# Routing-to-expert handover split into a token pass and a gate pass, with reordered logits, exponentials, low-weight preparation and an early Silu

A Trainium2 kernel in raw Bass, reviewed for correctness before it was run.

## The reference

~~~python
import numpy as np
import jax
import jax.numpy as jnp
def _softmax(x, axis=-1):
    return jax.nn.softmax(x, axis=axis)
def _gelu(x):
    return jax.nn.gelu(x, approximate=True)
def _silu(x):
    return jax.nn.silu(x)
def _sigmoid(x):
    return jax.nn.sigmoid(x)
def _layernorm(x, axis=-1, eps=1e-05):
    m = jnp.mean(x, axis=axis, keepdims=True)
    v = jnp.var(x, axis=axis, keepdims=True)
    return (x - m) / jnp.sqrt(v + eps)
def _scatter_add(tgt, idx, src, axis=0):
    return tgt.at[idx].add(src)
def _segment_sum(src, seg, n):
    return jax.ops.segment_sum(src, seg, n)
kernel_name = 'mk_adaln_ffn_d1_seqx_r4_a2b83c'
def setup_inputs(seed: int=0):
    np.random.seed(seed)
    _w = jnp.asarray
    def _rec_inputs():
        import jax
        import jax.numpy as jnp
        _rk = jax.random.key(seed)
        x = -7.109e-05 + 0.9999 * jax.random.normal(jax.random.fold_in(_rk, 1), (32, 64, 512), jnp.float32)
        _lenS = 64 - jax.random.randint(jax.random.fold_in(_rk, 7), (32,), 0, max(1, 64 // 4) + 1, jnp.int32)
        _lenS2 = 64 - jax.random.randint(jax.random.fold_in(_rk, 8), (32,), 0, max(1, 64 // 4) + 1, jnp.int32)
        itok_B_1_198 = jax.random.randint(jax.random.fold_in(_rk, 11), (32,), 1, 199, jnp.int32)
        return (x, itok_B_1_198)
    x, itok_B_1_198 = _rec_inputs()
    def _L0_cond_setup():
        import jax, jax.numpy as jnp
        import numpy as np
        B, C, T = (128, 64, 512)
        S, D = (200, 64)
        key = jax.random.key(seed)
        k1, k2, k3 = jax.random.split(key, 3)
        x = jax.random.normal(k1, (B, C, T), dtype=jnp.float32)
        conditions = jax.random.randint(k2, (B,), 0, S, dtype=jnp.int64)
        weights = jax.random.normal(k3, (S, C, D), dtype=jnp.float32) / jnp.sqrt(jnp.float32(C))
        return {'x': x, 'conditions': conditions, 'weights': weights}
    _L0_cond_all = _L0_cond_setup()
    _L0_cond_in = {k: v for k, v in _L0_cond_all.items() if k in ('weights',)}
    del _L0_cond_all
    def _L0_ffn_setup():
        import jax, jax.numpy as jnp
        import numpy as np
        E = 8
        CAPACITY_FACTOR = 1.25
        B, T, H, I = (4, 256, 512, 352)
        key = jax.random.key(seed)
        k0, k1, k2, k3, k4 = jax.random.split(key, 5)
        x = jax.random.normal(k0, (B, T, H), jnp.float32)
        Wr = jax.random.normal(k1, (E, H), jnp.float32) * 0.02
        Wg = jax.random.normal(k2, (E, I, H), jnp.float32) * 0.02
        Wu = jax.random.normal(k3, (E, I, H), jnp.float32) * 0.02
        Wd = jax.random.normal(k4, (E, H, I), jnp.float32) * 0.02
        return {'x': x, 'Wr': Wr, 'Wg': Wg, 'Wu': Wu, 'Wd': Wd}
    _L0_ffn_all = _L0_ffn_setup()
    _L0_ffn_in = {k: v for k, v in _L0_ffn_all.items() if k in ('Wr', 'Wg', 'Wu', 'Wd')}
    del _L0_ffn_all
    return {'x': x, 'itok_B_1_198': itok_B_1_198, 'L0_cond_weights': _L0_cond_in['weights'], 'L0_ffn_Wr': _L0_ffn_in['Wr'], 'L0_ffn_Wg': _L0_ffn_in['Wg'], 'L0_ffn_Wu': _L0_ffn_in['Wu'], 'L0_ffn_Wd': _L0_ffn_in['Wd']}
def reference(x, itok_B_1_198, L0_cond_weights, L0_ffn_Wr, L0_ffn_Wg, L0_ffn_Wu, L0_ffn_Wd):
    import jax
    import jax.numpy as jnp
    def _L0_cond_ref(x, conditions, weights):
        import jax, jax.numpy as jnp
        import numpy as np
        B, C, T = (128, 64, 512)
        S, D = (200, 64)
        w = weights[conditions]
        return jnp.einsum('bct,bcd->bdt', x, w)
    def _L0_ffn_ref(x, Wr, Wg, Wu, Wd):
        import jax, jax.numpy as jnp
        import numpy as np
        E = 8
        CAPACITY_FACTOR = 1.25
        B, T, H, I = (4, 256, 512, 352)
        Bb, Tt, Hh = x.shape
        N = Bb * Tt
        cap = max(1, int(CAPACITY_FACTOR * (N * 2 / E)))
        xf = x.reshape(N, Hh)
        logits = jnp.einsum('nh,eh->ne', xf, Wr)
        gate = jax.nn.softmax(logits, axis=-1)
        top2_val, top2_idx = jax.lax.top_k(gate, 2)
        flat_idx = jnp.concatenate([top2_idx[:, 0], top2_idx[:, 1]])
        flat_val = jnp.concatenate([top2_val[:, 0], top2_val[:, 1]])
        onehot = jax.nn.one_hot(flat_idx, E, dtype=jnp.int32)
        rank = (jnp.cumsum(onehot, axis=0) * onehot).sum(-1)
        keep = rank <= cap
        w_assign = jnp.where(keep, flat_val, 0.0)
        tok = jnp.tile(jnp.arange(N), 2)
        comb = jnp.zeros((N, E), x.dtype).at[tok, flat_idx].add(w_assign)
        g = jax.nn.silu(jnp.einsum('nh,eih->eni', xf, Wg))
        u = jnp.einsum('nh,eih->eni', xf, Wu)
        out_e = jnp.einsum('eni,ehi->enh', g * u, Wd)
        y = jnp.einsum('ne,enh->nh', comb, out_e)
        return y.reshape(Bb, Tt, Hh)
    x = x + _L0_ffn_ref(_L0_cond_ref(x, itok_B_1_198, L0_cond_weights), L0_ffn_Wr, L0_ffn_Wg, L0_ffn_Wu, L0_ffn_Wd)
    return x
_drawn_inputs = setup_inputs
def setup_inputs(seed=0):
    import zlib
    import numpy as np
    out = dict(_drawn_inputs(seed))
    spreads = {}
    factors = {'L0_cond_weights': 4.589,
     'L0_ffn_Wr': 5.386,
     'L0_ffn_Wg': 4.656,
     'L0_ffn_Wu': 4.544,
     'L0_ffn_Wd': 4.542}
    for name, (base, spread) in spreads.items():
        noise = np.random.default_rng([zlib.crc32(name.encode()), seed]).standard_normal(out[name].shape)
        drawn = base * np.exp(spread * noise) if base else spread * noise
        out[name] = jnp.asarray(drawn.astype(out[name].dtype))
    for name, factor in factors.items():
        out[name] = (out[name] * factor).astype(out[name].dtype)
    return out
~~~

## The kernel before

This version passed the check below.

~~~python
from contextlib import ExitStack
import concourse.bass as bass
from concourse import mybir
B, C, D, H = 32, 64, 64, 512
N = B * D
S = 200
E, I = 8, 352
TOP = 2
CAP = int(1.25 * (N * TOP / E))
P = 128
Q = 32
TT = N // P
KH = H // P
KI = (I + P - 1) // P
IP = KI * P
IR = I - (KI - 1) * P
TPE = CAP // P
NT = E * TPE
A = TOP * TT
FAR = 100000
UNIT = [(k * 2 * I, (k + 1) * 2 * I) for k in range(KH)] + [(KH * 2 * I, KH * 2 * I + KI * H)]
NU = len(UNIT)
DOWN = UNIT[-1][0]
WC = UNIT[-1][1]
XR = 4
GR = 4
NG = TT // GR
QTY = 3
POOL_PICKS = 14
PASS = 2 * TPE
FIRST = TPE + 1
AHEAD = 4
PASSES = (NT - FIRST) // PASS
F32 = mybir.dt.float32
F32R = mybir.dt.float32r
BF16 = mybir.dt.bfloat16
I32 = mybir.dt.int32
U32 = mybir.dt.uint32
U16 = mybir.dt.uint16
ALU = mybir.AluOpType
ACT = mybir.ActivationFunctionType
AX = mybir.AxisListType.X
def build(nc, x, xT, cond, wcond, wr, wg, wu, wd, out):
    xf_dram = nc.dram_tensor("xf_dram", (N, H), F32, kind="Internal").ap()
    ctx = ExitStack()
    with ctx:
        def sb(name, shape, dt=F32):
            return ctx.enter_context(nc.sbuf_tensor(name, shape, dt))
        def pb(name):
            return ctx.enter_context(nc.psum_tensor(name, [P, 512], F32))
        def sem(name):
            return ctx.enter_context(nc.semaphore(name))
        ident = sb("ident", [P, P])
        upper = sb("upper", [P, P], BF16)
        ones = sb("ones", [P, P], BF16)
        iota_e = sb("iota_e", [P, E])
        iota_p = sb("iota_p", [P, P])
        iota_t = sb("iota_t", [P, NT])
        row_in_c = sb("row_in_c", [P, 1])
        token1 = sb("token1", [P, TOP, TT])
        spare = sb("spare", [P, NT])
        carry = sb("carry", [P, E, A])
        zeros = sb("zeros", [P, H])
        condb = sb("condb", [P, TT], I32)
        cidx = sb("cidx", [P, TT], U32)
        wc_sb = sb("wc_sb", [P, TT, D])
        wbd = sb("wbd", [P, TT, 2 * D])
        wr_sb = sb("wr_sb", [P, KH, Q])
        x_sb = sb("x_sb", [P, TT, H])
        xf_sb = sb("xf_sb", [P, XR, H])
        xrT = sb("xrT", [P, NG, GR * P])
        xr = sb("xr", [P, TT, E])
        lg = sb("lg", [P, TT, E])
        mx = sb("mx", [P, TT])
        ex = sb("ex", [P, TT, E])
        sm = sb("sm", [P, TT])
        gate = sb("gate", [P, TT, E])
        v8 = sb("v8", [P, TT, 8])
        i8 = sb("i8", [P, TT, 8], U32)
        choice = sb("choice", [P, TOP, TT])
        val = sb("val", [P, TOP, TT])
        oh = sb("oh", [P, E, A], BF16)
        run = sb("run", [P, E, A])
        more = sb("more", [1, E], U16)
        rk = sb("rk", [P, E, A])
        r1 = sb("r1", [P, A])
        over = sb("over", [P, A])
        slot_f = sb("slot_f", [P, A])
        slot = sb("slot", [P, A], I32)
        slot_i = sb("slot_i", [P, 2, A], I32)
        slot_tp = sb("slot_tp", [P, 2, A])
        gate_hi = sb("gate_hi", [P, A], F32R)
        gate_lo = sb("gate_lo", [P, A], F32R)
        got = sb("got", [P, QTY, NT])
        empty = sb("empty", [P, NT])
        src_row = sb("src_row", [P, NT], U32)
        dst_row = sb("dst_row", [P, NT], U32)
        w_slot = sb("w_slot", [P, NT])
        raw = sb("raw", [P, WC])
        whi = sb("whi", [P, 2, WC], F32R)
        wlo = sb("wlo", [P, 2, WC], F32R)
        tiles = sb("tiles", [P, NG * KH * GR * P])
        xg = tiles[:, 0:TPE * H].rearrange("p (t h) -> p t h", h=H)
        y_sb = tiles[:, TPE * H:2 * TPE * H].rearrange("p (t h) -> p t h", h=H)
        xT_sb = tiles[:, :].rearrange("p (g k c) -> p g k c", g=NG, k=KH)
        pick_t = tiles[:, 0:A * NT].rearrange("p (a t) -> p a t", t=NT)
        pick_p = whi[:, 1, 0:A * P].rearrange("p (a q) -> p a q", q=P)
        what = wlo[:, 1, 0:A * QTY * NT].rearrange("p (a v t) -> p a v t", v=QTY, t=NT)
        xhi = sb("xhi", [P, 2, H], F32R)
        xlo = sb("xlo", [P, 2, H], F32R)
        g_sb = sb("g_sb", [P, I])
        h_sb = sb("h_sb", [P, IP])
        hhi = sb("hhi", [P, IP], F32R)
        hlo = sb("hlo", [P, IP], F32R)
        bank = [pb(f"bank{n}") for n in range(8)]
        ps_xf = bank[0:2]
        ps_xr, ps_lg = (bank[2], bank[3]), (bank[4], bank[7])
        ps_xrT = (bank[5], bank[6], bank[0], bank[1])
        ps_rank, ps_slot = bank[5], bank[6]
        ps_gate, ps_up, ps_hT, ps_xT, ps_y = bank[5], bank[6], bank[7], bank[2], bank[0]
        consts = sem("consts")
        CONSTS = 15
        cond_in = sem("cond_in")
        cidx_ok = sem("cidx_ok")
        wr_clear = sem("wr_clear")
        wr_in = sem("wr_in")
        zeros_ok = sem("zeros_ok")
        wc_in = [sem(f"wc_in{n}") for n in range(NG)]
        xT_in = [sem(f"xT_in{n}") for n in range(NG)]
        x_in = [sem(f"x_in{n}") for n in range(XR)]
        wbd_ok = sem("wbd_ok")
        xf_ps = sem("xf_ps")
        xf_ok = sem("xf_ok")
        xf_out = [sem(f"xf_out{n}") for n in range(XR)]
        xrT_ps = sem("xrT_ps")
        xrT_ok = sem("xrT_ok")
        xr_ps = sem("xr_ps")
        xr_ok = sem("xr_ok")
        lg_ps = sem("lg_ps")
        sub_ok = sem("sub_ok")
        ex_ok = sem("ex_ok")
        route = sem("route")
        oh_ok = sem("oh_ok")
        wbd_clear = sem("wbd_clear")
        rank_ps = sem("rank_ps")
        more_ok = sem("more_ok")
        slot_ok = sem("slot_ok")
        pool_pick_ok = sem("pool_pick_ok")
        pick_ok = sem("pick_ok")
        slot_ps = sem("slot_ps")
        lists_ok = sem("lists_ok")
        out_init = sem("out_init")
        raw_in = [sem(f"raw_in{u}") for u in range(NU)]
        pad_ok = sem("pad_ok")
        whi_ok = sem("whi_ok")
        wlo0_ok = sem("wlo0_ok")
        wlo_ok = sem("wlo_ok")
        xg_in = [sem(f"xg_in{n}") for n in range(TPE)]
        xT_ps = sem("xT_ps")
        xhi_ok = sem("xhi_ok")
        xlo_ok = sem("xlo_ok")
        gu_ps = sem("gu_ps")
        silu_ok = sem("silu_ok")
        h_ok = sem("h_ok")
        hT_ps = sem("hT_ps")
        hhi_ok = sem("hhi_ok")
        hlo_ok = sem("hlo_ok")
        y_ps = sem("y_ps")
        y_ok = sem("y_ok")
        y_out = [sem(f"y_out{n}") for n in range(TPE)]
        block = ctx.enter_context(nc.Block())
        x_t = x.rearrange("(j p) h -> p j h", p=P)
        xf_t = xf_dram.rearrange("(j p) h -> p j h", p=P)
        out_t = out[0:N, :].rearrange("(j p) h -> p j h", p=P)
        def over_tokens(eng, step):
            for s in range(XR):
                step(s, s)
            with eng.Fori(1, TT // XR) as i:
                for s in range(XR):
                    step(i * XR + s, s)
        def over_slots(eng, step):
            for s in range(FIRST):
                step(0, s)
            with eng.Fori(0, PASSES) as i:
                for s in range(FIRST, FIRST + PASS):
                    step(i, s)
            for s in range(FIRST, NT - PASS * PASSES):
                step(PASSES, s)
        def tile(i, s):
            return i * PASS + s
        def expert(i, s):
            return i * (PASS // TPE) + s // TPE
        def known(i, s):
            return i * PASS + s if isinstance(i, int) else FIRST
        @block.sync
        def _(sp):
            for half in range(2):
                sp.dma_start(condb[half * C:(half + 1) * C, :],
                             cond[half:half + 1, :].broadcast_to([C, TT])).then_inc(cond_in, 16)
            xT_v = xT.rearrange("(k p) c -> p k c", p=P)
            def load_xT(g):
                sp.dma_start(xT_sb[:, g, :, :],
                             xT_v[:, :, g * GR * P:(g + 1) * GR * P]).then_inc(xT_in[g], 16)
            load_xT(0)
            sp.wait_ge(wr_clear, 1)
            sp.dma_start(wr_sb[:, :, 0:E], wr.rearrange("(k p) e -> p k e", p=P)).then_inc(wr_in, 16)
            for g in range(1, NG):
                load_xT(g)
            def load_x(n, s):
                if not isinstance(n, int):
                    sp.wait_ge(x_in[s], (n - s) // XR * 16)
                sp.dma_start(x_sb[:, bass.ds(n, 1), :], x_t[:, bass.ds(n, 1), :]).then_inc(x_in[s], 16)
            def load_unit(e, u):
                a, b = UNIT[u]
                if u < KH:
                    for w, o in ((wg, a), (wu, a + I)):
                        sp.dma_start(raw[:, o:o + I], w[bass.ds(e, 1), u * P:(u + 1) * P, :]
                                     .rearrange("o p i -> (o p) i")).then_inc(raw_in[u], 16)
                else:
                    full = (KI - 1) * P
                    sp.dma_start(raw[:, a:a + (KI - 1) * H].rearrange("p (c h) -> p c h", c=KI - 1),
                                 wd[bass.ds(e, 1), 0:full, :]
                                 .rearrange("o (c p) h -> p (o c) h", p=P)).then_inc(raw_in[u], 16)
                    sp.dma_start(raw[0:IR, a + (KI - 1) * H:b], wd[bass.ds(e, 1), full:I, :]
                                 .rearrange("o p h -> (o p) h")).then_inc(raw_in[u], 16)
            over_tokens(sp, load_x)
            sp.wait_ge(pad_ok, 1)
            for u in range(NU):
                load_unit(0, u)
            for u in range(NU):
                sp.wait_ge(wlo0_ok, u + 1)
                load_unit(1, u)
            for t in range(AHEAD):
                sp.wait_ge(xg_in[t], 16)
            sp.wait_ge(zeros_ok, 1)
            for s in range(XR):
                sp.wait_ge(x_in[s], 16 * (TT // XR))
            for q in range(TT // XR):
                sp.dma_start(out_t[:, q * XR:(q + 1) * XR, :],
                             x_sb[:, q * XR:(q + 1) * XR, :]).then_inc(out_init, 16)
            for t in range(TPE):
                sp.dma_start(out[N + t * P:N + (t + 1) * P, :], zeros[:, :]).then_inc(out_init, 16)
            with sp.Fori(2, E) as e:
                for u in range(NU):
                    sp.wait_ge(wlo_ok, (e - 2) * NU + u + 1)
                    load_unit(e, u)
        @block.gpsimd
        def _(pool):
            for half in range(2):
                nc.gpsimd.iota(row_in_c[half * C:(half + 1) * C, :], [[0, 1]], base=0,
                               channel_multiplier=1,
                               allow_small_or_imprecise_dtypes=True).then_inc(consts, 1)
                pool.wait_ge(consts, half + 1)
            nc.gpsimd.memset(raw[96:P, DOWN + (KI - 1) * H:WC], 0.0).then_inc(pad_ok, 1)
            pool.wait_ge(pad_ok, 1)
            nc.gpsimd.memset(ident[:, :], 0.0).then_inc(consts, 1)
            pool.wait_ge(consts, 3)
            nc.gpsimd.affine_select(out=ident[:, :], in_=ident[:, :], compare_op=ALU.not_equal,
                                    fill=1.0, base=0, pattern=[[-1, P]],
                                    channel_multiplier=1).then_inc(consts, 1)
            pool.wait_ge(cidx_ok, 1)
            for j in range(TT):
                nc.gpsimd.indirect_dma_start(
                    out=wc_sb[:, j, :], out_offset=None, in_=wcond[:, :],
                    in_offset=bass.IndirectOffsetOnAxis(ap=cidx[:, j:j + 1], axis=0),
                ).then_inc(wc_in[j // GR], 16)
            nc.gpsimd.memset(upper[:, :], 1.0).then_inc(consts, 1)
            nc.gpsimd.memset(carry[:, :, :], 1.0).then_inc(consts, 1)
            pool.wait_ge(consts, 6)
            nc.gpsimd.affine_select(out=upper[:, :], in_=upper[:, :], compare_op=ALU.is_ge,
                                    fill=0.0, base=0, pattern=[[1, P]],
                                    channel_multiplier=-1).then_inc(consts, 1)
            nc.gpsimd.memset(carry[:, :, 0:1], 0.0).then_inc(consts, 1)
            nc.gpsimd.memset(ones[:, :], 1.0).then_inc(consts, 1)
            nc.gpsimd.memset(zeros[:, :], 0.0).then_inc(zeros_ok, 1)
            nc.gpsimd.memset(h_sb[:, I:IP], 0.0).then_inc(consts, 1)
            for t, pattern, base, step in (
                    (iota_e[:, :], [[1, E]], 0, 0), (iota_p[:, :], [[1, P]], 0, 0),
                    (iota_t[:, :], [[1, NT]], 0, 0), (token1[:, :, :], [[0, TOP], [P, TT]], 1, 1),
                    (spare[:, :], [[0, E], [P, TPE]], N + 1, 1)):
                nc.gpsimd.iota(t, pattern, base=base, channel_multiplier=step,
                               allow_small_or_imprecise_dtypes=True).then_inc(consts, 1)
            pool.wait_ge(slot_ok, 1)
            for n in range(A - POOL_PICKS, A):
                nc.gpsimd.tensor_scalar(pick_p[:, n, :], iota_p[:, :], slot_tp[:, 1, n:n + 1], None,
                                        ALU.is_equal).then_inc(pool_pick_ok, 1)
            pool.wait_ge(lists_ok, 3)
            for s in range(XR):
                pool.wait_ge(xf_out[s], 16 * (TT // XR))
            def gather(n):
                if n >= TPE:
                    pool.wait_ge(xT_ps, n - TPE + 1)
                nc.gpsimd.indirect_dma_start(
                    out=xg[:, n % TPE, :], out_offset=None, in_=xf_dram[:, :],
                    in_offset=bass.IndirectOffsetOnAxis(ap=src_row[:, n:n + 1], axis=0),
                ).then_inc(xg_in[n % TPE], 16)
            def scatter(n):
                if n % TPE == 0 and n > 0:
                    for q in range(TPE):
                        pool.wait_ge(y_out[q], 16 * (n // TPE))
                pool.wait_ge(y_ok, n + 1)
                nc.gpsimd.indirect_dma_start(
                    out=out[:, :], in_=y_sb[:, n % TPE, :], in_offset=None,
                    out_offset=bass.IndirectOffsetOnAxis(ap=dst_row[:, n:n + 1], axis=0),
                    compute_op=ALU.add,
                ).then_inc(y_out[n % TPE], 16)
            for n in range(AHEAD):
                gather(n)
            pool.wait_ge(out_init, 16 * (TT // XR + TPE))
            for n in range(NT):
                if n + AHEAD < NT:
                    gather(n + AHEAD)
                scatter(n)
            for t in range(TPE):
                pool.wait_ge(y_out[t], 16 * E)
        @block.scalar
        def _(act):
            def xf_store(n, s):
                act.wait_ge(xf_ok, n + 1)
                act.dma_start(xf_t[:, bass.ds(n, 1), :], xf_sb[:, s:s + 1, :]).then_inc(xf_out[s], 16)
            def xf_copy(n, s):
                act.wait_ge(xf_ps, n + 1)
                if not isinstance(n, int):
                    act.wait_ge(xf_out[s], (n - s) // XR * 16)
                nc.scalar.activation(xf_sb[:, s, :], ps_xf[s % 2][:, :], ACT.Copy).then_inc(xf_ok, 1)
                if not isinstance(n, int) or n > 0:
                    xf_store(n - 1, (s - 1) % XR)
            def exps(g):
                act.wait_ge(sub_ok, g + 1)
                js = slice(g * GR, (g + 1) * GR)
                nc.scalar.activation(ex[:, js, :], lg[:, js, :], ACT.Exp).then_inc(ex_ok, 1)
            def exps_and_copy(n, s):
                if isinstance(n, int):
                    exps(n)
                xf_copy(n, s)
            over_tokens(act, exps_and_copy)
            xf_store(TT - 1, (TT - 1) % XR)
            def w_high(u, e_in_pair, count):
                a, b = UNIT[u]
                act.wait_ge(raw_in[u], count)
                nc.scalar.activation(whi[:, e_in_pair, a:b], raw[:, a:b], ACT.Copy).then_inc(whi_ok, 1)
            for u in range(NU):
                w_high(u, 0, 32)
            def x_high(i, s):
                act.wait_ge(xT_ps, tile(i, s) + 1)
                nc.scalar.activation(xhi[:, s % 2, :], ps_xT[:, :], ACT.Copy).then_inc(xhi_ok, 1)
            def y_scale(i, s):
                act.wait_ge(y_ps, tile(i, s) + 1)
                if known(i, s) >= TPE:
                    act.wait_ge(y_out[s % TPE], expert(i, s) * 16)
                nc.scalar.activation(y_sb[:, s % TPE, :], ps_y[:, :], ACT.Copy,
                                     scale=w_slot[:, bass.ds(tile(i, s), 1)]).then_inc(y_ok, 1)
            def step(i, s):
                if known(i, s) < NT - 1:
                    x_high(i, s + 1)
                act.wait_ge(gu_ps, tile(i, s) + 1)
                nc.scalar.activation(g_sb[:, :], ps_gate[:, 0:I], ACT.Silu).then_inc(silu_ok, 1)
                if 1 <= known(i, s) <= NT - TPE:
                    w_high((s - 1) % NU, ((s - 1) // NU + 1) % 2, (expert(i, s - 1) + 2) * 32)
                if known(i, s) > 0:
                    y_scale(i, s - 1)
                act.wait_ge(hT_ps, tile(i, s) + 1)
                nc.scalar.activation(hhi[:, :], ps_hT[:, 0:IP], ACT.Copy).then_inc(hhi_ok, 1)
            act.wait_ge(lists_ok, 3)
            x_high(0, 0)
            over_slots(act, step)
            y_scale(PASSES, NT - 1 - PASS * PASSES)
        @block.vector
        def _(dve):
            nc.vector.memset(wr_sb[:, :, :], 0.0).then_inc(wr_clear, 1)
            dve.wait_ge(cond_in, 32)
            dve.wait_ge(consts, 2)
            nc.vector.tensor_scalar(cidx[:, :], condb[:, :], float(C), row_in_c[:, :], ALU.mult,
                                    ALU.add).then_inc(cidx_ok, 1)
            nc.vector.memset(wbd[:, :, :], 0.0).then_inc(wbd_clear, 1)
            dve.wait_ge(wbd_clear, 1)
            def diagonal(g):
                js = slice(g * GR, (g + 1) * GR)
                dve.wait_ge(wc_in[g], 16 * GR)
                for half in range(2):
                    rows = slice(half * C, (half + 1) * C)
                    nc.vector.tensor_copy(wbd[rows, js, half * D:(half + 1) * D],
                                          wc_sb[rows, js, :]).then_inc(wbd_ok, 1)
            chain = [0]
            def link(ins):
                chain[0] += 1
                ins.then_inc(route, 1)
                dve.wait_ge(route, chain[0])
            def group_gates(g):
                js = slice(g * GR, (g + 1) * GR)
                wide = [P, GR, E]
                dve.wait_ge(lg_ps, g + 1)
                lg_v = ps_lg[g % 2][:, g * GR * E:(g + 1) * GR * E].rearrange("p (j e) -> p j e", e=E)
                link(nc.vector.reduce_max(mx[:, js], lg_v, AX))
                nc.vector.tensor_tensor(lg[:, js, :], lg_v, mx[:, js].unsqueeze(2).broadcast_to(wide),
                                        ALU.subtract).then_inc(sub_ok, 1)
                dve.wait_ge(ex_ok, g + 1)
                link(nc.vector.reduce_sum(sm[:, js], ex[:, js, :], AX))
                link(nc.vector.reciprocal(sm[:, js], sm[:, js]))
                link(nc.vector.tensor_tensor(gate[:, js, :], ex[:, js, :],
                                             sm[:, js].unsqueeze(2).broadcast_to(wide), ALU.mult))
                for j in range(g * GR, (g + 1) * GR):
                    last = nc.vector.max(v8[:, j, :], gate[:, j, :])
                link(last)
                for j in range(g * GR, (g + 1) * GR):
                    last = nc.vector.max_index(i8[:, j, :], v8[:, j, :], gate[:, j, :])
                link(last)
            def xrT_copy(g):
                dve.wait_ge(xrT_ps, g + 1)
                nc.vector.tensor_copy(xrT[:, g, :], ps_xrT[g][:, :]).then_inc(xrT_ok, 1)
            def xr_sum(g):
                dve.wait_ge(xr_ps, g + 1)
                js = slice(g * GR, (g + 1) * GR)
                nc.vector.reduce_sum(xr[:, js, :], ps_xr[g % 2][:, :]
                                     .rearrange("p (j k c) -> p j c k", j=GR, k=KH)[:, :, 0:E, :],
                                     AX).then_inc(xr_ok, 1)
            for g in range(NG + 1):
                if g < NG:
                    xrT_copy(g)
                if g >= 1:
                    xr_sum(g - 1)
            for g in range(NG + 1):
                if g < NG:
                    diagonal(g)
                if g >= 1:
                    group_gates(g - 1)
            dve.wait_ge(consts, CONSTS)
            nc.vector.tensor_copy(choice[:, :, :], i8[:, :, 0:TOP].rearrange("p j c -> p c j"))
            link(nc.vector.tensor_copy(val[:, :, :], v8[:, :, 0:TOP].rearrange("p j c -> p c j")))
            ch = choice[:, :, :].rearrange("p c j -> p (c j)")
            nc.vector.tensor_tensor(oh[:, :, :], iota_e[:, :].unsqueeze(2).broadcast_to([P, E, A]),
                                    ch.unsqueeze(1).broadcast_to([P, E, A]),
                                    ALU.is_equal).then_inc(oh_ok, 1)
            gates = val[:, :, :].rearrange("p c j -> p (c j)")
            link(nc.vector.tensor_copy(gate_hi[:, :], gates))
            link(nc.vector.tensor_tensor(gate_lo[:, :], gates, gate_hi[:, :].bitcast(F32), ALU.subtract))
            dve.wait_ge(rank_ps, 1)
            EA = E * A
            within, total = ps_rank[:, 0:EA], ps_rank[:, EA:2 * EA]
            def flat(t):
                return t[:, :, :].rearrange("p e a -> p (e a)")
            link(nc.vector.tensor_tensor_scan(flat(run), flat(carry), total, 0.0, ALU.mult, ALU.add))
            nc.vector.tensor_scalar(more[:, :].unsqueeze(2), run[0:1, :, A - 1:A], -float((TPE - 1) * P),
                                    0.0, ALU.add, ALU.max).then_inc(more_ok, 1)
            dve.wait_ge(more_ok, 1)
            link(nc.vector.tensor_tensor(flat(run), flat(run), total, ALU.subtract))
            link(nc.vector.tensor_tensor(flat(rk), flat(run), within, ALU.add))
            link(nc.vector.tensor_tensor(flat(rk), flat(rk), flat(oh), ALU.mult))
            link(nc.vector.reduce_sum(r1[:, :], rk[:, :, :].rearrange("p e a -> p a e"), AX))
            nc.vector.tensor_scalar(over[:, :], r1[:, :], float(CAP), float(FAR), ALU.is_gt, ALU.mult)
            link(nc.vector.scalar_tensor_tensor(slot_f[:, :], ch, float(CAP), r1[:, :], ALU.mult, ALU.add))
            link(nc.vector.scalar_tensor_tensor(slot[:, :], over[:, :], -1.0, slot_f[:, :], ALU.add, ALU.add))
            nc.vector.tensor_scalar(slot_i[:, 0, :], slot[:, :], 7, None, ALU.arith_shift_right)
            link(nc.vector.tensor_scalar(slot_i[:, 1, :], slot[:, :], P - 1, None, ALU.bitwise_and))
            nc.vector.tensor_copy(slot_tp[:, :, :], slot_i[:, :, :]).then_inc(slot_ok, 1)
            dve.wait_ge(slot_ok, 1)
            toks = token1[:, :, :].rearrange("p c j -> p (c j)")
            AQ = A // 4
            for q in range(4):
                a = slice(q * AQ, (q + 1) * AQ)
                wide = [P, AQ, NT]
                link(nc.vector.tensor_tensor(
                    pick_t[:, a, :], iota_t[:, :].unsqueeze(1).broadcast_to(wide),
                    slot_tp[:, 0, a].unsqueeze(2).broadcast_to(wide), ALU.is_equal))
                for v, t in enumerate((toks, gate_hi[:, :].bitcast(F32), gate_lo[:, :].bitcast(F32))):
                    last = nc.vector.tensor_tensor(what[:, a, v, :], pick_t[:, a, :],
                                                   t[:, a].unsqueeze(2).broadcast_to(wide), ALU.mult)
                b = slice(q * AQ, min((q + 1) * AQ, A - POOL_PICKS))
                if b.start < b.stop:
                    last = nc.vector.tensor_tensor(
                        pick_p[:, b, :], iota_p[:, :].unsqueeze(1).broadcast_to([P, b.stop - b.start, P]),
                        slot_tp[:, 1, b].unsqueeze(2).broadcast_to([P, b.stop - b.start, P]), ALU.is_equal)
                last.then_inc(pick_ok, 1)
            dve.wait_ge(slot_ps, 1)
            link(nc.vector.tensor_copy(got[:, :, :], ps_slot[:, 0:QTY * NT]
                                       .rearrange("p (v t) -> p v t", v=QTY)))
            nc.vector.tensor_scalar(src_row[:, :], got[:, 0, :], -1.0, 0.0, ALU.add,
                                    ALU.max).then_inc(lists_ok, 1)
            link(nc.vector.scalar_tensor_tensor(empty[:, :], got[:, 0, :], 0.0, spare[:, :],
                                                ALU.is_equal, ALU.mult))
            nc.vector.scalar_tensor_tensor(dst_row[:, :], got[:, 0, :], -1.0, empty[:, :], ALU.add,
                                           ALU.add).then_inc(lists_ok, 1)
            nc.vector.tensor_tensor(w_slot[:, :], got[:, 1, :], got[:, 2, :], ALU.add).then_inc(lists_ok, 1)
            for u, (a, b) in enumerate(UNIT):
                dve.wait_ge(whi_ok, u + 1)
                nc.vector.tensor_tensor(wlo[:, 0, a:b], raw[:, a:b], whi[:, 0, a:b].bitcast(F32),
                                        ALU.subtract).then_inc(wlo0_ok, 1)
            def x_low(i, s):
                dve.wait_ge(xhi_ok, tile(i, s) + 1)
                nc.vector.tensor_tensor(xlo[:, s % 2, :], ps_xT[:, :], xhi[:, s % 2, :].bitcast(F32),
                                        ALU.subtract).then_inc(xlo_ok, 1)
            def step(i, s):
                if known(i, s) < NT - 1:
                    x_low(i, s + 1)
                dve.wait_ge(silu_ok, tile(i, s) + 1)
                nc.vector.tensor_tensor(h_sb[:, 0:I], g_sb[:, :], ps_up[:, 0:I], ALU.mult).then_inc(h_ok, 1)
                if 1 <= known(i, s) <= NT - TPE:
                    a, b = UNIT[(s - 1) % NU]
                    half = ((s - 1) // NU + 1) % 2
                    dve.wait_ge(whi_ok, tile(i, s) + NU)
                    nc.vector.tensor_tensor(wlo[:, half, a:b], raw[:, a:b], whi[:, half, a:b].bitcast(F32),
                                            ALU.subtract).then_inc(wlo_ok, 1)
                dve.wait_ge(hhi_ok, tile(i, s) + 1)
                nc.vector.tensor_tensor(hlo[:, :], ps_hT[:, 0:IP], hhi[:, :].bitcast(F32),
                                        ALU.subtract).then_inc(hlo_ok, 1)
            x_low(0, 0)
            over_slots(dve, step)
        @block.tensor
        def _(pe):
            def router(g):
                pe.wait_ge(xT_in[g], 16)
                for k in range(KH):
                    last = nc.tensor.matmul(ps_xrT[g][k * Q:(k + 1) * Q, :], wr_sb[:, k, :],
                                            xT_sb[:, g, k, :], start=True, stop=True)
                last.then_inc(xrT_ps, 1)
            def turn(g):
                pe.wait_ge(xrT_ok, g + 1)
                if g >= 2:
                    pe.wait_ge(xr_ok, g - 1)
                for j in range(GR):
                    last = nc.tensor.transpose(ps_xr[g % 2][:, j * P:(j + 1) * P],
                                               xrT[:, g, j * P:(j + 1) * P], ident[:, :])
                last.then_inc(xr_ps, 1)
            def logits(g):
                pe.wait_ge(xr_ok, g + 1)
                pe.wait_ge(wbd_ok, 2 * (g + 1))
                if g >= 2:
                    pe.wait_ge(sub_ok, g - 1)
                for j in range(g * GR, (g + 1) * GR):
                    last = nc.tensor.matmul(ps_lg[g % 2][:, j * E:(j + 1) * E], wbd[:, j, :], xr[:, j, :],
                                            start=True, stop=True)
                last.then_inc(lg_ps, 1)
            def condition(j):
                pe.wait_ge(x_in[j % XR], 16 * (j // XR + 1))
                if j >= 2:
                    pe.wait_ge(xf_ok, j - 1)
                nc.tensor.matmul(ps_xf[j % 2][:, :], wbd[:, j, :], x_sb[:, j, :],
                                 start=True, stop=True).then_inc(xf_ps, 1)
            pe.wait_ge(wr_in, 16)
            pe.wait_ge(consts, 4)
            for g in range(NG + 1):
                if g < NG:
                    router(g)
                if g >= 1:
                    turn(g - 1)
            BEFORE_RANKS, BEFORE_SLOTS = 7, TT
            for g in range(NG):
                logits(g)
                condition(g)
            for j in range(NG, BEFORE_RANKS):
                condition(j)
            pe.wait_ge(consts, CONSTS)
            pe.wait_ge(oh_ok, 1)
            o = oh[:, :, :].rearrange("p e a -> p (e a)")
            nc.tensor.matmul(ps_rank[:, 0:E * A], upper[:, :], o, start=True, stop=True)
            nc.tensor.matmul(ps_rank[:, E * A:2 * E * A], ones[:, :], o,
                             start=True, stop=True).then_inc(rank_ps, 1)
            for j in range(BEFORE_RANKS, BEFORE_SLOTS):
                condition(j)
            for a in range(A):
                if a % (A // 4) == 0:
                    pe.wait_ge(pick_ok, a // (A // 4) + 1)
                if a >= A - POOL_PICKS:
                    pe.wait_ge(pool_pick_ok, a - (A - POOL_PICKS) + 1)
                last = nc.tensor.matmul(ps_slot[:, 0:QTY * NT], pick_p[:, a, :],
                                        what[:, a, :, :].rearrange("p v t -> p (v t)"),
                                        start=(a == 0), stop=(a == A - 1))
            last.then_inc(slot_ps, 1)
            for j in range(BEFORE_SLOTS, TT):
                condition(j)
            def x_turn(i, s):
                pe.wait_ge(xg_in[s % TPE], (expert(i, s) + 1) * 16)
                if known(i, s) > 0:
                    pe.wait_ge(xlo_ok, tile(i, s))
                for k in range(KH):
                    last = nc.tensor.transpose(ps_xT[:, k * P:(k + 1) * P],
                                               xg[:, s % TPE, k * P:(k + 1) * P], ident[:, :])
                last.then_inc(xT_ps, 1)
            def gate_up(s, ks):
                half = (s // TPE) % 2
                for k in ks:
                    g, u = k * 2 * I, k * 2 * I + I
                    c = slice(k * P, (k + 1) * P)
                    for q, (left, right) in enumerate(((xhi, whi), (xhi, wlo), (xlo, whi))):
                        for ps, o in ((ps_gate, g), (ps_up, u)):
                            last = nc.tensor.matmul(ps[:, 0:I], left[:, s % 2, c], right[:, half, o:o + I],
                                                    start=(k == 0 and q == 0), stop=(k == KH - 1 and q == 2))
                if KH - 1 in ks:
                    last.then_inc(gu_ps, 1)
            def in_last_tile(i, s):
                if s % TPE == TPE - 1:
                    return pe.value_load(more[0:1, bass.ds(expert(i, s), 1)])
            def down(i, s):
                half = (s // TPE) % 2
                left_over = in_last_tile(i, s)
                pe.wait_ge(hlo_ok, tile(i, s) + 1)
                if s % TPE == 0 and known(i, s) > 0:
                    pe.wait_ge(wlo_ok, tile(i, s))
                if known(i, s) > 0:
                    pe.wait_ge(y_ok, tile(i, s))
                def products():
                    for c in range(KI):
                        o = DOWN + c * H
                        for q, (left, right) in enumerate(((hhi, whi), (hhi, wlo), (hlo, whi))):
                            last = nc.tensor.matmul(ps_y[:, :], left[:, c * P:(c + 1) * P],
                                                    right[:, half, o:o + H],
                                                    start=(c == 0 and q == 0), stop=(c == KI - 1 and q == 2))
                    last.then_inc(y_ps, 1)
                if left_over is None:
                    products()
                else:
                    with pe.If(left_over > 0):
                        products()
                    with pe.Else():
                        pe.sem_inc(y_ps, 1)
            def step(i, s):
                left_over = in_last_tile(i, s)
                pe.wait_ge(xlo_ok, tile(i, s) + 1)
                if known(i, s) == 0:
                    pe.wait_ge(wlo0_ok, NU)
                elif s % TPE == 0:
                    pe.wait_ge(wlo_ok, tile(i, s) - 1)
                def products():
                    gate_up(s, (0, 1))
                    if known(i, s) < NT - 1:
                        x_turn(i, s + 1)
                    gate_up(s, (2, 3))
                if left_over is None:
                    products()
                else:
                    with pe.If(left_over > 0):
                        products()
                    with pe.Else():
                        if known(i, s) < NT - 1:
                            x_turn(i, s + 1)
                        pe.sem_inc(gu_ps, 1)
                if known(i, s) > 0:
                    down(i, s - 1)
                pe.wait_ge(h_ok, tile(i, s) + 1)
                for c in range(KI):
                    last = nc.tensor.transpose(ps_hT[:, c * P:(c + 1) * P], h_sb[:, c * P:(c + 1) * P],
                                               ident[:, :])
                last.then_inc(hT_ps, 1)
            pe.wait_ge(more_ok, 1)
            x_turn(0, 0)
            over_slots(pe, step)
            down(PASSES, NT - 1 - PASS * PASSES)
def kernel(x, itok_B_1_198, L0_cond_weights, L0_ffn_Wr, L0_ffn_Wg, L0_ffn_Wu, L0_ffn_Wd):
    import numpy as np
    import concourse.bacc as bacc
    from concourse.bass_utils import run_bass_kernel_spmd
    arrays = {
        "x": np.asarray(x).reshape(B * C, H),
        "xT": np.asarray(x).reshape(B * C, H).T,
        "cond": np.asarray(itok_B_1_198).reshape(TT, 2).T,
        "wcond": np.asarray(L0_cond_weights).reshape(S * C, D),
        "wr": np.asarray(L0_ffn_Wr).T,
        "wg": np.asarray(L0_ffn_Wg).transpose(0, 2, 1),
        "wu": np.asarray(L0_ffn_Wu).transpose(0, 2, 1),
        "wd": np.asarray(L0_ffn_Wd).transpose(0, 2, 1),
    }
    arrays = {name: np.ascontiguousarray(a) for name, a in arrays.items()}
    nc = bacc.Bacc("TRN2", target_bir_lowering=False, num_devices=1)
    ins = [nc.dram_tensor(name, a.shape, mybir.dt.from_np(a.dtype), kind="ExternalInput").ap()
           for name, a in arrays.items()]
    out = nc.dram_tensor("out", (N + CAP, H), F32, kind="ExternalOutput").ap()
    build(nc, *ins, out)
    r = run_bass_kernel_spmd(nc, [arrays], core_ids=[0])
    return r.results[0]["out"][0:N].reshape(B, C, H)
~~~

## The change

The change shortens the path from routing to the first expert tile. The slot matmuls are split so that token rows come out first and let the gathers start, while the gate values follow in a second pass through another PSUM bank. The last low-weight unit and `w_slot` move behind the first `x_low`, the Silu table is warmed while ACT waits, and logits and exponentials run one group ahead of the condition matmuls.

~~~diff
--- before.py
+++ after.py
@@ -102,11 +102,12 @@
         tiles = sb("tiles", [P, NG * KH * GR * P])
         xg = tiles[:, 0:TPE * H].rearrange("p (t h) -> p t h", h=H)
         y_sb = tiles[:, TPE * H:2 * TPE * H].rearrange("p (t h) -> p t h", h=H)
         xT_sb = tiles[:, :].rearrange("p (g k c) -> p g k c", g=NG, k=KH)
-        pick_t = tiles[:, 0:A * NT].rearrange("p (a t) -> p a t", t=NT)
+        pick_t = tiles[:, 2 * TPE * H:2 * TPE * H + A * NT].rearrange("p (a t) -> p a t", t=NT)
         pick_p = whi[:, 1, 0:A * P].rearrange("p (a q) -> p a q", q=P)
-        what = wlo[:, 1, 0:A * QTY * NT].rearrange("p (a v t) -> p a v t", v=QTY, t=NT)
+        what_tok = wlo[:, 1, 0:A * NT].rearrange("p (a t) -> p a t", t=NT)
+        what_gate = wlo[:, 1, A * NT:3 * A * NT].rearrange("p (a v t) -> p a v t", v=2, t=NT)
         xhi = sb("xhi", [P, 2, H], F32R)
         xlo = sb("xlo", [P, 2, H], F32R)
         g_sb = sb("g_sb", [P, I])
         h_sb = sb("h_sb", [P, IP])
@@ -115,9 +116,9 @@
         bank = [pb(f"bank{n}") for n in range(8)]
         ps_xf = bank[0:2]
         ps_xr, ps_lg = (bank[2], bank[3]), (bank[4], bank[7])
         ps_xrT = (bank[5], bank[6], bank[0], bank[1])
-        ps_rank, ps_slot = bank[5], bank[6]
+        ps_rank, ps_slot, ps_slot_gate = bank[5], bank[6], bank[7]
         ps_gate, ps_up, ps_hT, ps_xT, ps_y = bank[5], bank[6], bank[7], bank[2], bank[0]
         consts = sem("consts")
         CONSTS = 15
         cond_in = sem("cond_in")
@@ -146,9 +147,11 @@
         more_ok = sem("more_ok")
         slot_ok = sem("slot_ok")
         pool_pick_ok = sem("pool_pick_ok")
         pick_ok = sem("pick_ok")
+        gate_pick_ok = sem("gate_pick_ok")
         slot_ps = sem("slot_ps")
+        w_slot_ok = sem("w_slot_ok")
         lists_ok = sem("lists_ok")
         out_init = sem("out_init")
         raw_in = [sem(f"raw_in{u}") for u in range(NU)]
         pad_ok = sem("pad_ok")
@@ -159,8 +162,9 @@
         xT_ps = sem("xT_ps")
         xhi_ok = sem("xhi_ok")
         xlo_ok = sem("xlo_ok")
         gu_ps = sem("gu_ps")
+        silu_warm = sem("silu_warm")
         silu_ok = sem("silu_ok")
         h_ok = sem("h_ok")
         hT_ps = sem("hT_ps")
         hhi_ok = sem("hhi_ok")
@@ -283,9 +287,9 @@
             pool.wait_ge(slot_ok, 1)
             for n in range(A - POOL_PICKS, A):
                 nc.gpsimd.tensor_scalar(pick_p[:, n, :], iota_p[:, :], slot_tp[:, 1, n:n + 1], None,
                                         ALU.is_equal).then_inc(pool_pick_ok, 1)
-            pool.wait_ge(lists_ok, 3)
+            pool.wait_ge(lists_ok, 1)
             for s in range(XR):
                 pool.wait_ge(xf_out[s], 16 * (TT // XR))
             def gather(n):
                 if n >= TPE:
@@ -306,8 +310,9 @@
                 ).then_inc(y_out[n % TPE], 16)
             for n in range(AHEAD):
                 gather(n)
             pool.wait_ge(out_init, 16 * (TT // XR + TPE))
+            pool.wait_ge(lists_ok, 2)
             for n in range(NT):
                 if n + AHEAD < NT:
                     gather(n + AHEAD)
                 scatter(n)
@@ -329,11 +334,12 @@
                 act.wait_ge(sub_ok, g + 1)
                 js = slice(g * GR, (g + 1) * GR)
                 nc.scalar.activation(ex[:, js, :], lg[:, js, :], ACT.Exp).then_inc(ex_ok, 1)
             def exps_and_copy(n, s):
-                if isinstance(n, int):
-                    exps(n)
+                if isinstance(n, int) and n + 1 < NG:
+                    exps(n + 1)
                 xf_copy(n, s)
+            exps(0)
             over_tokens(act, exps_and_copy)
             xf_store(TT - 1, (TT - 1) % XR)
             def w_high(u, e_in_pair, count):
                 a, b = UNIT[u]
@@ -347,8 +353,10 @@
             def y_scale(i, s):
                 act.wait_ge(y_ps, tile(i, s) + 1)
                 if known(i, s) >= TPE:
                     act.wait_ge(y_out[s % TPE], expert(i, s) * 16)
+                elif known(i, s) == 0:
+                    act.wait_ge(w_slot_ok, 1)
                 nc.scalar.activation(y_sb[:, s % TPE, :], ps_y[:, :], ACT.Copy,
                                      scale=w_slot[:, bass.ds(tile(i, s), 1)]).then_inc(y_ok, 1)
             def step(i, s):
                 if known(i, s) < NT - 1:
@@ -360,10 +368,12 @@
                 if known(i, s) > 0:
                     y_scale(i, s - 1)
                 act.wait_ge(hT_ps, tile(i, s) + 1)
                 nc.scalar.activation(hhi[:, :], ps_hT[:, 0:IP], ACT.Copy).then_inc(hhi_ok, 1)
-            act.wait_ge(lists_ok, 3)
+            act.wait_ge(zeros_ok, 1)
+            nc.scalar.activation(g_sb[:, 0:1], zeros[:, 0:1], ACT.Silu).then_inc(silu_warm, 1)
             x_high(0, 0)
+            act.wait_ge(silu_warm, 1)
             over_slots(act, step)
             y_scale(PASSES, NT - 1 - PASS * PASSES)
         @block.vector
         def _(dve):
@@ -461,31 +471,41 @@
                 wide = [P, AQ, NT]
                 link(nc.vector.tensor_tensor(
                     pick_t[:, a, :], iota_t[:, :].unsqueeze(1).broadcast_to(wide),
                     slot_tp[:, 0, a].unsqueeze(2).broadcast_to(wide), ALU.is_equal))
-                for v, t in enumerate((toks, gate_hi[:, :].bitcast(F32), gate_lo[:, :].bitcast(F32))):
-                    last = nc.vector.tensor_tensor(what[:, a, v, :], pick_t[:, a, :],
-                                                   t[:, a].unsqueeze(2).broadcast_to(wide), ALU.mult)
+                last = nc.vector.tensor_tensor(what_tok[:, a, :], pick_t[:, a, :],
+                                               toks[:, a].unsqueeze(2).broadcast_to(wide), ALU.mult)
                 b = slice(q * AQ, min((q + 1) * AQ, A - POOL_PICKS))
                 if b.start < b.stop:
                     last = nc.vector.tensor_tensor(
                         pick_p[:, b, :], iota_p[:, :].unsqueeze(1).broadcast_to([P, b.stop - b.start, P]),
                         slot_tp[:, 1, b].unsqueeze(2).broadcast_to([P, b.stop - b.start, P]), ALU.is_equal)
                 last.then_inc(pick_ok, 1)
+            def gate_picks(q):
+                a = slice(q * AQ, (q + 1) * AQ)
+                for v, t in enumerate((gate_hi, gate_lo)):
+                    last = nc.vector.tensor_tensor(
+                        what_gate[:, a, v, :], pick_t[:, a, :],
+                        t[:, a].bitcast(F32).unsqueeze(2).broadcast_to([P, AQ, NT]), ALU.mult)
+                last.then_inc(gate_pick_ok, 1)
+            gate_picks(0)
             dve.wait_ge(slot_ps, 1)
-            link(nc.vector.tensor_copy(got[:, :, :], ps_slot[:, 0:QTY * NT]
-                                       .rearrange("p (v t) -> p v t", v=QTY)))
+            link(nc.vector.tensor_copy(got[:, 0, :], ps_slot[:, 0:NT]))
             nc.vector.tensor_scalar(src_row[:, :], got[:, 0, :], -1.0, 0.0, ALU.add,
                                     ALU.max).then_inc(lists_ok, 1)
             link(nc.vector.scalar_tensor_tensor(empty[:, :], got[:, 0, :], 0.0, spare[:, :],
                                                 ALU.is_equal, ALU.mult))
             nc.vector.scalar_tensor_tensor(dst_row[:, :], got[:, 0, :], -1.0, empty[:, :], ALU.add,
                                            ALU.add).then_inc(lists_ok, 1)
-            nc.vector.tensor_tensor(w_slot[:, :], got[:, 1, :], got[:, 2, :], ALU.add).then_inc(lists_ok, 1)
-            for u, (a, b) in enumerate(UNIT):
+            def w0_low(u):
+                a, b = UNIT[u]
                 dve.wait_ge(whi_ok, u + 1)
                 nc.vector.tensor_tensor(wlo[:, 0, a:b], raw[:, a:b], whi[:, 0, a:b].bitcast(F32),
                                         ALU.subtract).then_inc(wlo0_ok, 1)
+            for q in range(1, 4):
+                gate_picks(q)
+            for u in range(KH):
+                w0_low(u)
             def x_low(i, s):
                 dve.wait_ge(xhi_ok, tile(i, s) + 1)
                 nc.vector.tensor_tensor(xlo[:, s % 2, :], ps_xT[:, :], xhi[:, s % 2, :].bitcast(F32),
                                         ALU.subtract).then_inc(xlo_ok, 1)
@@ -503,8 +523,13 @@
                 dve.wait_ge(hhi_ok, tile(i, s) + 1)
                 nc.vector.tensor_tensor(hlo[:, :], ps_hT[:, 0:IP], hhi[:, :].bitcast(F32),
                                         ALU.subtract).then_inc(hlo_ok, 1)
             x_low(0, 0)
+            dve.wait_ge(slot_ps, 2)
+            link(nc.vector.tensor_copy(got[:, 1:3, :], ps_slot_gate[:, 0:2 * NT]
+                                       .rearrange("p (v t) -> p v t", v=2)))
+            nc.vector.tensor_tensor(w_slot[:, :], got[:, 1, :], got[:, 2, :], ALU.add).then_inc(w_slot_ok, 1)
+            w0_low(KH)
             over_slots(dve, step)
         @block.tensor
         def _(pe):
             def router(g):
@@ -542,13 +567,14 @@
                 if g < NG:
                     router(g)
                 if g >= 1:
                     turn(g - 1)
-            BEFORE_RANKS, BEFORE_SLOTS = 7, TT
-            for g in range(NG):
+            BEFORE_RANKS, BEFORE_SLOTS = 4, TT
+            logits(0)
+            for g in range(1, NG):
                 logits(g)
-                condition(g)
-            for j in range(NG, BEFORE_RANKS):
+                condition(g - 1)
+            for j in range(NG - 1, BEFORE_RANKS):
                 condition(j)
             pe.wait_ge(consts, CONSTS)
             pe.wait_ge(oh_ok, 1)
             o = oh[:, :, :].rearrange("p e a -> p (e a)")
@@ -561,10 +587,16 @@
                 if a % (A // 4) == 0:
                     pe.wait_ge(pick_ok, a // (A // 4) + 1)
                 if a >= A - POOL_PICKS:
                     pe.wait_ge(pool_pick_ok, a - (A - POOL_PICKS) + 1)
-                last = nc.tensor.matmul(ps_slot[:, 0:QTY * NT], pick_p[:, a, :],
-                                        what[:, a, :, :].rearrange("p v t -> p (v t)"),
+                last = nc.tensor.matmul(ps_slot[:, 0:NT], pick_p[:, a, :], what_tok[:, a, :],
+                                        start=(a == 0), stop=(a == A - 1))
+            last.then_inc(slot_ps, 1)
+            for a in range(A):
+                if a % (A // 4) == 0:
+                    pe.wait_ge(gate_pick_ok, a // (A // 4) + 1)
+                last = nc.tensor.matmul(ps_slot_gate[:, 0:2 * NT], pick_p[:, a, :],
+                                        what_gate[:, a, :, :].rearrange("p v t -> p (v t)"),
                                         start=(a == 0), stop=(a == A - 1))
             last.then_inc(slot_ps, 1)
             for j in range(BEFORE_SLOTS, TT):
                 condition(j)
@@ -593,9 +625,11 @@
             def down(i, s):
                 half = (s // TPE) % 2
                 left_over = in_last_tile(i, s)
                 pe.wait_ge(hlo_ok, tile(i, s) + 1)
-                if s % TPE == 0 and known(i, s) > 0:
+                if known(i, s) == 0:
+                    pe.wait_ge(wlo0_ok, NU)
+                elif s % TPE == 0:
                     pe.wait_ge(wlo_ok, tile(i, s))
                 if known(i, s) > 0:
                     pe.wait_ge(y_ok, tile(i, s))
                 def products():
@@ -616,9 +650,9 @@
             def step(i, s):
                 left_over = in_last_tile(i, s)
                 pe.wait_ge(xlo_ok, tile(i, s) + 1)
                 if known(i, s) == 0:
-                    pe.wait_ge(wlo0_ok, NU)
+                    pe.wait_ge(wlo0_ok, KH)
                 elif s % TPE == 0:
                     pe.wait_ge(wlo_ok, tile(i, s) - 1)
                 def products():
                     gate_up(s, (0, 1))
~~~

## The check

The check is the build for the chip, then a run in the instruction-level simulator with its race detector on. The run must end, and the outputs must be finite and agree with the reference within bounds. The ways it can end:

A. it passes
B. a data race: two accesses to the same memory (SBUF, PSUM or DRAM) that nothing orders, a PSUM bank conflict among them
C. a semaphore race: a wait that different increments can meet, or an increment or clear that is not ordered with a wait and can change what the wait sees
D. deadlock or hang: instructions wait on each other for ever, whether the build finds the cycle, the simulator stops, or the run times out
E. NaN or inf turns up in an output or on the way
F. wrong values: finite, but they differ from the reference by more than the check allows
G. a read of memory that was never written or still holds another tile's data, or an access out of bounds
H. the build refuses the kernel: no space, an operand or instruction that the hardware rules do not allow, or a check of the builder such as low-precision accumulation
I. the chip stops the program with an error

## The review, before the run

**SBUF overlays.** `tiles` has 8192 columns. `xg` takes 0–2560, `y_sb` 2560–5120 and the moved `pick_t` 5120–6400, so all three are disjoint and in bounds. This matters because `gate_picks(1..3)` still read `pick_t` after the first `lists_ok`, while `gather` already writes `xg`. The earlier tenant `xT_sb` was last read by `router`; DVE passed `xrT_ps` 4 before it writes `pick_t`.

In half 1 of `wlo`, `what_tok` takes 0–1280 and `what_gate` 1280–3840, inside 4352.

**Overwriting the picks.** ACT dropped `act.wait_ge(lists_ok, 3)`, so its later writes to `whi[:, 1]` (over `pick_p`) need another order. The first is `w_high(0, 1, 64)` at s=1, after `gu_ps` 2. PE issues that tile's gate/up matmuls after both slot loops. ACT has also passed `hT_ps` 1, which follows `h_ok` 1, which DVE gives only after `slot_ps` 2. DVE's first write to `wlo[:, 1]` comes after its own `dve.wait_ge(slot_ps, 2)`.

**PSUM.**
- Bank 7 holds `ps_lg[1]`, then `ps_slot_gate`, then `ps_hT`. DVE's last read of `ps_lg[1]` precedes `gate_pick_ok` 1, which PE awaits.
- DVE copies `ps_slot_gate` before `h_ok` 1, which PE awaits before the first `ps_hT` transpose.
- While DVE reads `ps_slot` in bank 6, PE writes bank 7. Bank 6 returns as `ps_up` only after `xlo_ok` 1, issued after the `got[:, 0, :]` copy.
- Each slot bank has one accumulation group, opened at `a == 0`, so no second start clears a partial sum.

**Counts.**
- `lists_ok` now has two increments. Pool waits 1 for `src_row` and 2 before any scatter reads `dst_row`.
- `slot_ps` has two increments, awaited as 1 and 2. `gate_pick_ok` has four, awaited as 1 to 4.
- `wlo0_ok` still reaches 5. PE waits 4 before gate/up, which uses units 0–3, and 5 in `down(0)`, which uses unit 4.
- `y_scale(0, 0)` waits `w_slot_ok`; later scales follow on the same engine.
- Pool writes picks 18–31 and DVE 0–17. The token loop awaits all fourteen pool increments, so the gate loop need not.

**Deadlock.** Three new orders deserve a walk.
- ACT runs exps 0, exps 1, copy 0, exps 2, copy 1, exps 3, copy 2. PE runs logits 0, logits 1, condition 0, logits 2, condition 1, logits 3, condition 2. exps 3 needs logits 3, which needs only `sub_ok` 2 and its inputs. condition 2 needs `xf_ok` 1, and copy 0 precedes exps 2.
- `w0_low(KH)` now follows `x_low(0, 0)`, which needs `xT_ps` 1, hence gather 0, hence `lists_ok` 1 and `xf_out`. None of these needs SP's wait for `wlo0_ok` 5. Gathers 0–3 precede Pool's `out_init` wait, so SP still reaches the output initialisation.
- PE's gate loop needs `gate_picks(1..3)`, which DVE runs after `slot_ps` 1. PE gives that before the gate loop, so there is no cycle.

**Initialisation and same-engine order.** The warm Silu reads `zeros` after `zeros_ok` and writes only `g_sb[:, 0:1]`; `silu_warm` is awaited before the real Silu. `got[:, 1:3, :]` goes through `link` before the `w_slot` add. `gate_hi` and `gate_lo` were linked earlier.

**Early condition matmuls.** Banks 0 and 1 held `ps_xrT[2]` and `ps_xrT[3]`. `turn(3)` waits `xrT_ok` 4 before any condition, so they are free.

**Shapes and numerics.** `what_gate[:, a, :, :]` merges to 80 contiguous columns, and the token operand has 40. Both match their outputs, and dtypes are unchanged. The products and their order in `a` are as before, so the values should not move.

**Least trusted place.** The lost ACT wait on `lists_ok` had ordered several things at once: `w_slot`, the picks and the bank reads. Each has a replacement above: `w_slot_ok`, `gu_ps`/`hT_ps`, and `h_ok`.

Chances: A 91%, B 3%, C 1%, D 2%, E 0.5%, F 1%, G 0.5%, H 1%, I 0%.

Forecast: A

## The result

The version passed the check.

## An earlier try

An earlier version of this change failed with a data race:

~~~text
RaceCondition: Single-core race (core 0)
WRITE(tiles) without proper synchronization with prior op READ(tiles) which is DVE instruction #107, but this WRITE is only synchronized with DVE instructions through #103. The current op is SDMA packets on SWDGE queue 0 (qPoolDynamic) engines 0,1,2,3,4,5,6,7,8,9,10,11,12,13,14,15 (#16 on engine 0).
Prior Instruction I-1254 : DVE TensorTensor out=[dt.float32r@wlo_set+6312:[[8704, 128], [80, 8], [1, 40]]] in=[dt.float32@tiles_set+320:[[8192, 128], [1, 320]], dt.float32@gate_lo_set+8:[[32, 128], [1, 8], [0, 40]]] op=AluOpType.mult  update:S[gate_pick_ok]++1
Current Instruction I-328 :  PL DMACopy out=[dt.float32@tiles_set:[[8192, 128], [1, 512]]] in=[dt.float32@xf_dram_set:[[512, 2048], [1, 512]], dt.uint32@src_row_set:[[40, 128], [1, 1]], R[Pool_last_index_326]] queue=qPoolDynamic mode=Copy oob_is_err=True cce_op=AluOpType.bypass single_packet=False ant_dge_precooked=False  update:S[xg_in0]+=16
~~~

From that version to this one:

~~~diff
--- before.py
+++ after.py
@@ -103,7 +103,7 @@
         xg = tiles[:, 0:TPE * H].rearrange("p (t h) -> p t h", h=H)
         y_sb = tiles[:, TPE * H:2 * TPE * H].rearrange("p (t h) -> p t h", h=H)
         xT_sb = tiles[:, :].rearrange("p (g k c) -> p g k c", g=NG, k=KH)
-        pick_t = tiles[:, 0:A * NT].rearrange("p (a t) -> p a t", t=NT)
+        pick_t = tiles[:, 2 * TPE * H:2 * TPE * H + A * NT].rearrange("p (a t) -> p a t", t=NT)
         pick_p = whi[:, 1, 0:A * P].rearrange("p (a q) -> p a q", q=P)
         what_tok = wlo[:, 1, 0:A * NT].rearrange("p (a t) -> p a t", t=NT)
         what_gate = wlo[:, 1, A * NT:3 * A * NT].rearrange("p (a v t) -> p a v t", v=2, t=NT)
@@ -163,6 +163,7 @@
         xhi_ok = sem("xhi_ok")
         xlo_ok = sem("xlo_ok")
         gu_ps = sem("gu_ps")
+        silu_warm = sem("silu_warm")
         silu_ok = sem("silu_ok")
         h_ok = sem("h_ok")
         hT_ps = sem("hT_ps")
@@ -368,7 +369,10 @@
                     y_scale(i, s - 1)
                 act.wait_ge(hT_ps, tile(i, s) + 1)
                 nc.scalar.activation(hhi[:, :], ps_hT[:, 0:IP], ACT.Copy).then_inc(hhi_ok, 1)
+            act.wait_ge(zeros_ok, 1)
+            nc.scalar.activation(g_sb[:, 0:1], zeros[:, 0:1], ACT.Silu).then_inc(silu_warm, 1)
             x_high(0, 0)
+            act.wait_ge(silu_warm, 1)
             over_slots(act, step)
             y_scale(PASSES, NT - 1 - PASS * PASSES)
         @block.vector
~~~

## Which parts matter

Each of these was run through the same check:

- the change without its part at lines 333 to 366 (from `if isinstance(n, int):`) of the kernel before: deadlocked ("DeadlockException: Deadlock detected! / simulate(): machine quiescent with 17 timeline(s) still parked — deadlock: /   core 0 I-1268: parked on SemWait { wait: SyncWait { sync_type: semaphore, id: 160, ant_name: Some("xhi_ok"), wait_mode: sem_ge_imm, wait_value: Some(1), wait_reg: None }, receive_overhead_ns: 7 }")

## Why

The change lets the gathers start before the gate values exist, and the first tile before `w_slot` does. Each order that the old `act.wait_ge(lists_ok, 3)` and `pool.wait_ge(lists_ok, 3)` gave in one stroke had to be given again or made unneeded.

**`pick_t` against `xg`.** `pool.wait_ge(lists_ok, 1)` covers DVE only up to `src_row`. `gate_picks(1)` to `gate_picks(3)` come later in DVE's code and still read `pick_t`.

`pick_t` now starts at column `2 * TPE * H` = 5120 and ends at 6400. `xg` is columns 0 to 2560, so the gathers share no byte with it.

The earlier try kept `pick_t` at column 0, and it raced. The reported read starts at `tiles` column 320, uses `gate_lo` from 8, and writes `wlo` at 6312 = 4352 + 1280 + 640 + 40. That is the `gate_lo` product of `gate_picks(1)`. The reported write is 512 columns from 0 with `src_row` at column 0, so it is `gather(0)`; columns 320 to 511 are shared.

Counting DVE compute instructions back from #107 gives the `gate_hi` product, `dst_row`, `empty`, and `src_row` at #103. That is exactly what the first `lists_ok` covers.

The new place lies over `xT_sb` groups 2 and 3. `xrT_copy(3)` waits for `xrT_ps` 4, so the router has read them before DVE writes there.

**ACT's entry to the tile loop.** The run without the ACT part (lines 333 to 366) keeps `act.wait_ge(lists_ok, 3)`. It deadlocked with a wait for `xhi_ok` 1, which is DVE's `x_low(0, 0)`.

- DVE's code runs: `src_row` (first `lists_ok`), `dst_row` (second), `gate_picks(1..3)`, `w0_low(0..3)`, then `x_low(0, 0)`. `w_slot` follows that, and it increments `w_slot_ok`.
- ACT's code runs: the token loop, the five `w_high` calls, the kept wait, then `x_high(0, 0)`.

So DVE waits for ACT's `x_high(0, 0)`, and ACT waits for a third `lists_ok` that no instruction gives. ACT's own parked line is not among the printed text; the code supplies it. Leaving the third increment on `w_slot` would close a cycle instead, because `w_slot` stands after `x_low(0, 0)` (not run).

That left-out part also holds the new order of the exponentials, the `w_slot_ok` wait and the warming Silu. The code gives no block from the old exponential order, but the run does not separate them.

**What replaces the ACT wait.** `x_high` waits for `xT_ps`. The first scale by `w_slot` waits for `w_slot_ok` 1. ACT's first write over `pick_p`, in `w_high` at s=1, follows `gu_ps` 2, which PE gives after both slot loops. The code also has a longer path to the order for `w_slot`: before `y_scale(0, 0)` ACT has passed `hT_ps` 1, which follows `h_ok` 1, which DVE gives after the add (the kernel without the `w_slot_ok` wait was not run).

**Split of `wlo0_ok`.** Gate and up use units 0 to 3, so `pe.wait_ge(wlo0_ok, KH)` suffices. `down` for tile 0 reads unit 4 and waits for `NU`. Keeping `NU` in `step` would not block in itself, since what `w0_low(KH)` stands behind (the first `x_low`, `slot_ps` 2 and `whi_ok` 5) does not depend on that wait (not run).

**Bank 7.** It goes from `ps_lg[1]` to `ps_slot_gate` to `ps_hT`. PE's `gate_pick_ok` wait covers the first handover. PE's `h_ok` wait covers the second, since DVE copies the gates before `over_slots`.

**Not settled.** The time saved, and the margin of the outputs within the bounds, are not shown. The later version also adds the warming Silu. The race text names only `tiles`, so the moved overlay is the relevant edit, but no run has it alone.

## On a chip

The pass shows the orders hold in the simulator with its race detector on; it does not show that the overlap saves time on a chip. Whether the early Silu hides a table load rests on where the compiler places that load: the Trainium skill's page "ScalarE: Activation LUTs" says a load is placed before an activation that needs one and that a switch costs about 2.7 µs, and no measurement here shows it hidden.

## The review in hindsight

The forecast was right. The deciding step was the first one: "`gate_picks(1..3)` still read `pick_t` after the first `lists_ok`, while `gather` already writes `xg`", closed with the column ranges 0–2560, 2560–5120 and 5120–6400. That is the pair of accesses on which the earlier try raced, found from the code alone.

It also named the dropped ACT wait as the least trusted place and gave a replacement for each thing it had ordered. It counted that "`lists_ok` now has two increments". The same count shows why that wait had to go: a wait for 3 could never be met. The review treated the removal only as lost ordering and did not say this, which is a small gap and did not affect the forecast.

The deadlock walk placed `w0_low(KH)` after `x_low(0, 0)` and followed it back to gather 0, and that reading agrees with the pass.

## What to carry to other kernels

When a consumer is released at an earlier increment, list every instruction the producer still has after that increment, and check what bytes it reads or writes against what the released engine reads or writes. Overlays are the first place to look, as the `pick_t` and `xg` race shows. When an increment moves to another semaphore, recount every wait on the old one on all engines: one wait left at the old total parks its engine, and then every engine that depends on it.
